# A change to a kernel

A Trainium2 kernel in Tile. Each change is traced through the code before it is run; then its result is given, and at the end why.

## The inputs

From the reference program:

~~~python
kernel_name = 'mk_seq_preln_d1_jaxref_r8_6f34af'
~~~

The reference program's inputs, by name, type and shape:

~~~text
L0_attn_x: float32 [4, 512, 256]
L0_attn_W_in: float32 [256, 256]
L0_attn_b_in: float32 [256]
L0_attn_W_gx: float32 [8, 32, 16]
L0_attn_b_gx: float32 [8, 16]
L0_attn_W_ga: float32 [8, 32, 16]
L0_attn_b_ga: float32 [8, 16]
L0_attn_a_real: float32 [128]
L0_attn_a_imag: float32 [128]
L0_attn_W_out: float32 [256, 256]
L0_attn_b_out: float32 [256]
L0_ffn_gate_w: float32 [32, 256]
L0_ffn_w11: float32 [32, 128, 256]
L0_ffn_w33: float32 [32, 128, 256]
L0_ffn_w22: float32 [32, 256, 128]
L0_ffn_sw1: float32 [256, 256]
L0_ffn_sw2: float32 [256, 256]
L0_ffn_sw3: float32 [256, 256]
~~~

## The kernel

This version passes the check below.

~~~python
import math
from contextlib import ExitStack
import concourse.bass as bass
import concourse.tile as tile
from concourse import mybir
from concourse.masks import make_identity
from concourse._compat import with_exitstack
F32 = mybir.dt.float32
AF = mybir.ActivationFunctionType
ALU = mybir.AluOpType
AX = mybir.AxisListType
PSUM = bass.MemoryType.PSUM
DRAM = bass.MemoryType.DRAM
P = 128
B, T, D = 4, 512, 256
KC = D // P
E, INTER = 32, 128
NSH = 2
G, TOPK_G, TOPK = 8, 4, 6
EPG = E // G
ROUTE_SCALE = 2.5
NT = T // P
EC = 4
CH = 32
NCH = T // CH
LN_EPS = 1e-5
TWO_PI = 2.0 * math.pi
MAGIC = 1.5 * 2.0**23
C_BIN, C_BGX, C_BGA, C_AR, C_AI, C_BOUT, NVEC = 0, 2, 3, 4, 5, 6, 8
@with_exitstack
def kernel_body(ctx, tc, x, w_in, w_gx, w_ga, vecs, w_out, gate, w11, w33, w22, sw1, sw3, sw2, out):
    nc = tc.nc
    V, A, PE, GP, SP = nc.vector, nc.scalar, nc.tensor, nc.gpsimd, nc.sync
    const = ctx.enter_context(tc.tile_pool(name="const", bufs=1))
    wts = ctx.enter_context(tc.tile_pool(name="wts", bufs=1))
    tmp = ctx.enter_context(tc.tile_pool(name="tmp", bufs=1))
    act2 = ctx.enter_context(tc.tile_pool(name="act2", bufs=2))
    ffn = ctx.enter_context(tc.tile_pool(name="ffn", bufs=2))
    small = ctx.enter_context(tc.tile_pool(name="small", bufs=2))
    dram = ctx.enter_context(tc.tile_pool(name="dram", bufs=2, space=DRAM))
    ps_a = ctx.enter_context(tc.tile_pool(name="ps_a", bufs=2, space=PSUM))
    ps_gu = ctx.enter_context(tc.tile_pool(name="ps_gu", bufs=2, space=PSUM))
    ps_y = ctx.enter_context(tc.tile_pool(name="ps_y", bufs=1, space=PSUM))
    def load_x(b):
        t = act2.tile([P, KC, T], F32, tag="x", name=f"x_{b}")
        SP.dma_start(out=t, in_=x[:, b])
        return t
    xs = {0: load_x(0)}
    vec = const.tile([P, NVEC], F32, name="vec")
    SP.dma_start(out=vec, in_=vecs)
    win_sb = const.tile([P, KC, D], F32, name="win_sb")
    SP.dma_start(out=win_sb, in_=w_in.rearrange("(k p) m -> p k m", p=P))
    nh, hi, hj = w_gx.shape
    hpk = nh // KC
    gws = []
    for name, w in (("wgx_sb", w_gx), ("wga_sb", w_ga)):
        t = const.tile([P, KC, hpk * hj], F32, name=name)
        GP.memset(t, 0.0)
        wv = w.rearrange("(k h) i j -> h i k j", k=KC)
        for h in range(hpk):
            SP.dma_start(out=t[h * hi : (h + 1) * hi, :, h * hj : (h + 1) * hj], in_=wv[h])
        gws.append(t)
    wgx_sb, wga_sb = gws
    wout_sb = const.tile([P, KC, D], F32, name="wout_sb")
    SP.dma_start(out=wout_sb, in_=w_out.rearrange("(k p) m -> p k m", p=P))
    gate_sb = const.tile([P, KC, E], F32, name="gate_sb")
    SP.dma_start(out=gate_sb, in_=gate)
    experts = []
    def load_experts(n, srcs, name):
        t1 = wts.tile([P, n, KC, INTER], F32, name=f"w1_{name}")
        t3 = wts.tile([P, n, KC, INTER], F32, name=f"w3_{name}")
        t2 = wts.tile([P, n, D], F32, name=f"w2_{name}")
        for t, s in zip((t1, t3, t2), srcs):
            SP.dma_start(out=t, in_=s)
        for i in range(n):
            experts.append((t1[:, i], t3[:, i], t2[:, i]))
    load_experts(NSH, (sw1, sw3, sw2), "sh")
    xs[1] = load_x(1)
    for c in range(E // EC):
        cut = slice(c * EC, (c + 1) * EC)
        load_experts(EC, (w11[:, cut], w33[:, cut], w22[:, cut]), f"e{c}")
    ident = const.tile([P, P], F32, name="ident")
    make_identity(nc, ident)
    ones = const.tile([P, P], F32, name="ones")
    V.memset(ones, 1.0 / D)
    eps = const.tile([P, 1], F32, name="eps")
    V.memset(eps, LN_EPS)
    keep = const.tile([P, T], F32, name="keep")
    V.memset(keep, 1.0)
    V.memset(keep.rearrange("p (c s) -> p c s", s=CH)[:, :, 0:1], 0.0)
    grp = const.tile([P, NT, G + 8 - TOPK_G], F32, name="grp")
    V.memset(grp, -1.0)
    cand = const.tile([P, NT, E + 8 - TOPK], F32, name="cand")
    V.memset(cand, -3.0)
    aim = const.tile([P, 1], F32, name="aim")
    V.tensor_scalar(aim, vec[:, C_AI : C_AI + 1], 1.0 / TWO_PI, None, ALU.mult)
    ar = vec[:, C_AR : C_AR + 1]
    sp_u = const.tile([P, 1], F32, name="sp_u")
    V.scalar_tensor_tensor(sp_u, ar, -1.0, ar, ALU.mult, ALU.max)
    A.activation(sp_u, sp_u, AF.Exp, scale=-1.0)
    sp_s = const.tile([P, 1], F32, name="sp_s")
    V.tensor_scalar(sp_s, sp_u, 2.0, None, ALU.add)
    V.reciprocal(sp_s, sp_s)
    V.tensor_mul(sp_s, sp_s, sp_u)
    sp_q = const.tile([P, 1], F32, name="sp_q")
    V.tensor_mul(sp_q, sp_s, sp_s)
    sp_p = const.tile([P, 1], F32, name="sp_p")
    V.memset(sp_p, 1.0 / 17.0)
    for n in (15, 13, 11, 9, 7, 5, 3, 1):
        V.tensor_scalar(sp_p, sp_p, sp_q, 1.0 / n, ALU.mult, ALU.add)
    V.tensor_mul(sp_p, sp_p, sp_s)
    sp_m = const.tile([P, 1], F32, name="sp_m")
    V.tensor_scalar(sp_m, ar, 0.0, None, ALU.max)
    V.scalar_tensor_tensor(sp_m, sp_p, 2.0, sp_m, ALU.mult, ALU.add)
    hlog = const.tile([P, 1], F32, name="hlog")
    V.tensor_scalar(hlog, sp_m, -4.0, None, ALU.mult)
    def layernorm(dst, src, b, which):
        mean = ps_a.tile([P, T], F32, tag="a", name=f"mean{which}_{b}")
        for k in range(KC):
            PE.matmul(mean, ones, src[:, k], start=(k == 0), stop=(k == KC - 1))
        for k in range(KC):
            V.tensor_tensor(dst[:, k], src[:, k], mean, ALU.subtract)
        sq = tmp.tile([P, KC, T], F32, tag="sq", name=f"sq{which}_{b}")
        A.activation(sq, dst, AF.Square)
        var = ps_a.tile([P, T], F32, tag="a", name=f"var{which}_{b}")
        for k in range(KC):
            PE.matmul(var, ones, sq[:, k], start=(k == 0), stop=(k == KC - 1))
        rstd = sq[:, 0]
        A.activation(rstd, var, AF.Sqrt, bias=eps)
        V.reciprocal(rstd, rstd)
        for k in range(KC):
            V.tensor_mul(dst[:, k], dst[:, k], rstd)
    def attention(b):
        def t512(tag):
            return tmp.tile([P, T], F32, tag=tag, name=f"{tag}_{b}")
        def fraction(dst, src, k):
            V.tensor_scalar(k, src, MAGIC, MAGIC, ALU.add, ALU.subtract)
            V.tensor_sub(dst, src, k)
        def sincos(s, c, turns):
            A.activation(c, turns, AF.Sin, scale=math.pi)
            A.activation(s, turns, AF.Sin, scale=TWO_PI)
            A.activation(c, c, AF.Square)
            V.tensor_scalar(c, c, -2.0, 1.0, ALU.mult, ALU.add)
        xb = xs[b]
        xn = tmp.tile([P, KC, T], F32, tag="xn", name=f"xn_{b}")
        layernorm(xn, xb, b, 1)
        xh = tmp.tile([P, KC, T], F32, tag="xh", name=f"xh_{b}")
        for m in range(KC):
            ph = ps_a.tile([P, T], F32, tag="a", name=f"ph_{b}_{m}")
            for k in range(KC):
                PE.matmul(ph, win_sb[:, k, m * P : (m + 1) * P], xn[:, k], start=(k == 0), stop=(k == KC - 1))
            A.activation(xh[:, m], ph, AF.Identity, bias=vec[:, C_BIN + m : C_BIN + m + 1])
        gx, ga = t512("gx"), t512("ga")
        for g, w, col in ((ga, wga_sb, C_BGA), (gx, wgx_sb, C_BGX)):
            pg = ps_a.tile([P, T], F32, tag="a", name=f"pg_{b}_{col}")
            half = w.shape[2]
            for k in range(KC):
                PE.matmul(pg[k * half : (k + 1) * half], w[:, k], xh[:, k], start=True, stop=True)
            A.activation(g, pg, AF.Sigmoid, bias=vec[:, col : col + 1])
        th, kk, s, c = t512("th"), t512("kk"), t512("s"), t512("c")
        V.tensor_scalar(th, ga, aim, None, ALU.mult)
        fraction(th, th, kk)
        ph = t512("ph")
        V.tensor_tensor_scan(ph, keep, th, 0.0, ALU.mult, ALU.add)
        phc = ph.rearrange("p (c s) -> p c s", s=CH)
        ck = small.tile([P, NCH], F32, tag="ck", name=f"ck_{b}")
        cs = small.tile([P, NCH], F32, tag="cs", name=f"cs_{b}")
        co = small.tile([P, NCH + 1], F32, tag="co", name=f"co_{b}")
        V.tensor_copy(cs, phc[:, :, CH - 1])
        fraction(cs, cs, ck)
        V.memset(co[:, 0:1], 0.0)
        V.tensor_tensor_scan(co[:, 1:], keep[:, 1 : NCH + 1], cs, 0.0, ALU.mult, ALU.add)
        V.tensor_tensor(phc, phc, co[:, :NCH].unsqueeze(2).to_broadcast([P, NCH, CH]), ALU.add)
        fraction(ph, ph, kk)
        sincos(s, c, th)
        sphi, cphi = t512("sphi"), t512("cphi")
        sincos(sphi, cphi, ph)
        u, r = kk, th
        A.activation(u, ga, AF.Tanh, scale=hlog)
        V.tensor_scalar(r, u, -1.0, 1.0, ALU.mult, ALU.add)
        V.reciprocal(r, r)
        V.scalar_tensor_tensor(u, u, 2.0, r, ALU.mult, ALU.mult)
        mag = t512("mag")
        V.tensor_scalar(mag, u, 1.0, None, ALU.add)
        V.scalar_tensor_tensor(u, u, 2.0, u, ALU.add, ALU.mult)
        V.scalar_tensor_tensor(r, u, 1.0, s, ALU.add, ALU.mult)
        V.tensor_mul(s, r, s)
        zr, zi = t512("zr"), t512("zi")
        V.scalar_tensor_tensor(zr, s, 2.0, u, ALU.mult, ALU.subtract)
        V.scalar_tensor_tensor(zi, r, -2.0, c, ALU.mult, ALU.mult)
        A.activation(s, zr, AF.Square)
        A.activation(c, zi, AF.Square)
        V.scalar_tensor_tensor(s, s, 1e-30, c, ALU.max, ALU.add)
        A.activation(s, s, AF.Sqrt)
        V.tensor_add(s, s, zr)
        wr, wi = zr, zi
        A.activation(wr, s, AF.Sqrt, scale=0.5)
        V.reciprocal(r, wr)
        V.scalar_tensor_tensor(wi, zi, 0.5, r, ALU.mult, ALU.mult)
        V.tensor_mul(wr, wr, gx)
        V.tensor_mul(wi, wi, gx)
        V.tensor_mul(r, wr, cphi)
        V.tensor_mul(u, wi, sphi)
        V.tensor_add(r, r, u)
        V.tensor_mul(wi, wi, cphi)
        V.tensor_mul(wr, wr, sphi)
        V.tensor_sub(wi, wi, wr)
        wr = r
        xr, xi = xh[:, 0], xh[:, 1]
        yr, yi = s, c
        V.tensor_mul(yr, wr, xr)
        V.tensor_mul(u, wi, xi)
        V.tensor_sub(yr, yr, u)
        V.tensor_mul(yi, wr, xi)
        V.tensor_mul(u, wi, xr)
        V.tensor_add(yi, yi, u)
        gr, gi = zr, zi
        V.tensor_tensor_scan(gr, mag, yr, 0.0, ALU.mult, ALU.add)
        V.tensor_tensor_scan(gi, mag, yi, 0.0, ALU.mult, ALU.add)
        h = tmp.tile([P, KC, T], F32, tag="xn", name=f"h_{b}")
        V.tensor_mul(h[:, 0], gr, cphi)
        V.tensor_mul(u, gi, sphi)
        V.tensor_sub(h[:, 0], h[:, 0], u)
        V.tensor_mul(h[:, 1], gr, sphi)
        V.tensor_mul(u, gi, cphi)
        V.tensor_add(h[:, 1], h[:, 1], u)
        x1 = act2.tile([P, KC, T], F32, tag="x1", name=f"x1_{b}")
        for m in range(KC):
            po = ps_a.tile([P, T], F32, tag="a", name=f"po_{b}_{m}")
            for k in range(KC):
                PE.matmul(po, wout_sb[:, k, m * P : (m + 1) * P], h[:, k], start=(k == 0), stop=(k == KC - 1))
            V.scalar_tensor_tensor(x1[:, m], po, vec[:, C_BOUT + m : C_BOUT + m + 1], xb[:, m], ALU.add, ALU.add)
        xn2 = act2.tile([P, KC, T], F32, tag="xn2", name=f"xn2_{b}")
        layernorm(xn2, x1, b, 2)
        return x1, xn2
    def route(b, xn2):
        def sm(tag, *shape):
            return small.tile([P, *shape], F32, tag=tag, name=f"{tag}_{b}")
        pl = ps_a.tile([P, NT, E], F32, tag="a", name=f"pl_{b}")
        for t in range(NT):
            for k in range(KC):
                PE.matmul(pl[:, t], xn2[:, k, t * P : (t + 1) * P], gate_sb[:, k], start=(k == 0), stop=(k == KC - 1))
        sc = sm("sc", NT, E)
        A.activation(sc, pl, AF.Sigmoid)
        V.tensor_reduce(grp[:, :, :G], sc.rearrange("p t (g e) -> p t g e", e=EPG), AX.X, ALU.max)
        top = sm("top", NT, 8)
        for t in range(NT):
            V.max(out=top[:, t], in_=grp[:, t])
        V.memset(top[:, :, TOPK_G:], -1.0)
        grep = sm("grep", NT, G + 8 - TOPK_G)
        for t in range(NT):
            V.match_replace(out=grep[:, t], in_to_replace=top[:, t], in_values=grp[:, t], imm_value=-2.0)
        gsel = sm("gsel", NT, G)
        V.tensor_scalar(gsel, grep[:, :, :G], -2.0, None, ALU.is_equal)
        gout = sm("gout", NT, G)
        V.tensor_scalar(gout, gsel, -1.0, None, ALU.add)
        def per_expert(v):
            return v.rearrange("p t g -> p (t g)").unsqueeze(2).to_broadcast([P, NT * G, EPG])
        w = sm("w", NT, E)
        wg = w.rearrange("p t (g e) -> p (t g) e", e=EPG)
        V.tensor_tensor(wg, sc.rearrange("p t (g e) -> p (t g) e", e=EPG), per_expert(gsel), ALU.mult)
        V.tensor_tensor(wg, wg, per_expert(gout), ALU.add)
        V.tensor_copy(cand[:, :, :E], w)
        top2 = sm("top2", NT, 8)
        for t in range(NT):
            V.max(out=top2[:, t], in_=cand[:, t])
        V.memset(top2[:, :, TOPK:], -3.0)
        crep = sm("crep", NT, E + 8 - TOPK)
        for t in range(NT):
            V.match_replace(out=crep[:, t], in_to_replace=top2[:, t], in_values=cand[:, t], imm_value=-2.0)
        V.scalar_tensor_tensor(w, crep[:, :, :E], -2.0, sc, ALU.is_equal, ALU.mult)
        den = sm("den", NT)
        V.tensor_reduce(den, w, AX.X, ALU.add)
        V.reciprocal(den, den)
        V.tensor_scalar(den, den, ROUTE_SCALE, None, ALU.mult)
        V.tensor_tensor(w, w, den.unsqueeze(2).to_broadcast([P, NT, E]), ALU.mult)
        pt = ps_a.tile([P, T], F32, tag="a", name=f"pt_{b}")
        for t in range(NT):
            PE.transpose(pt[:E, t * P : (t + 1) * P], w[:, t], ident)
        wT = small.tile([E, T], F32, tag="wT", name=f"wT_{b}")
        A.copy(wT, pt[:E])
        wd = dram.tile([E, T], F32, tag="wd", name=f"wd_{b}")
        SP.dma_start(out=wd, in_=wT)
        return wd
    def moe(b, x1, xn2, wd):
        n = NSH + E
        y = [ps_y.tile([P, T], F32, tag=f"y{m}", name=f"y_{b}_{m}") for m in range(KC)]
        bc = {}
        def down(i, a):
            for m in range(KC):
                PE.matmul(y[m], experts[i][2][:, m * P : (m + 1) * P], a, start=(i == 0), stop=(i == n - 1))
        before = None
        for i in range(n):
            w1, w3, _ = experts[i]
            e = i - NSH
            if e >= 0 and e % EC == 0:
                bc[e // EC] = ffn.tile([P, EC, T], F32, tag="bc", name=f"bc_{b}_{e}")
                SP.dma_start(out=bc[e // EC], in_=wd[e : e + EC].partition_broadcast(P))
            g = ps_gu.tile([P, T], F32, tag="g", name=f"g_{b}_{i}")
            v = ps_gu.tile([P, T], F32, tag="v", name=f"v_{b}_{i}")
            for dst, w in ((g, w1), (v, w3)):
                for k in range(KC):
                    PE.matmul(dst, w[:, k], xn2[:, k], start=(k == 0), stop=(k == KC - 1))
            if before is not None:
                down(*before)
            s = ffn.tile([P, T], F32, tag="silu", name=f"silu_{b}_{i}", bufs=3)
            A.activation(s, g, AF.Silu)
            if e >= 0:
                GP.tensor_tensor(s, s, bc[e // EC][:, e % EC], ALU.mult)
            a = ffn.tile([P, T], F32, tag="act", name=f"act_{b}_{i}")
            V.tensor_tensor(a, v, s, ALU.mult)
            before = (i, a)
        down(*before)
        for m in range(KC):
            o = ffn.tile([P, T], F32, tag="silu", name=f"o_{b}_{m}", bufs=3)
            V.tensor_tensor(o, y[m], x1[:, m], ALU.add)
            SP.dma_start(out=out[:, b, m], in_=o)
    ready = {}
    def front(b):
        x1, xn2 = attention(b)
        ready[b] = (x1, xn2, route(b, xn2))
    front(0)
    for b in range(B):
        if b + 1 < B:
            if b + 1 not in xs:
                xs[b + 1] = load_x(b + 1)
            front(b + 1)
        moe(b, *ready.pop(b))
def kernel(**inputs):
    import numpy as np
    import concourse.bacc as bacc
    from concourse.bass_utils import run_bass_kernel_spmd
    def get(name):
        return np.asarray(inputs[name])
    def attn(name):
        return get("L0_attn_" + name)
    def up(w):
        return w.reshape(-1, INTER, KC, P).transpose(3, 0, 2, 1)
    cols = [attn("b_in").reshape(2, P), attn("b_gx").reshape(1, P), attn("b_ga").reshape(1, P),
            attn("a_real").reshape(1, P), attn("a_imag").reshape(1, P), attn("b_out").reshape(2, P)]
    args = {
        "x": attn("x").reshape(B, T, KC, P).transpose(3, 0, 2, 1),
        "w_in": attn("W_in"),
        "w_gx": attn("W_gx"),
        "w_ga": attn("W_ga"),
        "vecs": np.concatenate(cols, 0).T,
        "w_out": attn("W_out"),
        "gate": get("L0_ffn_gate_w").reshape(E, KC, P).transpose(2, 1, 0),
        "w11": up(get("L0_ffn_w11")),
        "w33": up(get("L0_ffn_w33")),
        "w22": get("L0_ffn_w22").transpose(2, 0, 1),
        "sw1": up(get("L0_ffn_sw1")),
        "sw3": up(get("L0_ffn_sw3")),
        "sw2": get("L0_ffn_sw2").reshape(D, NSH, INTER).transpose(2, 1, 0),
    }
    nc = bacc.Bacc("TRN2", target_bir_lowering=False, num_devices=1)
    arrays, aps = {}, []
    for name, a in args.items():
        a = np.ascontiguousarray(a)
        arrays[f"in_{name}_dram"] = a
        aps.append(nc.dram_tensor(f"in_{name}_dram", a.shape, mybir.dt.from_np(a.dtype), kind="ExternalInput").ap())
    aps.append(nc.dram_tensor("out_dram", (P, B, KC, T), F32, kind="ExternalOutput").ap())
    with tile.TileContext(nc) as tc:
        kernel_body(tc, *aps)
    r = run_bass_kernel_spmd(nc, [arrays], core_ids=[0])
    got = r.results[0]["out_dram"]
    return np.ascontiguousarray(got.transpose(1, 3, 2, 0)).reshape(B, T, D)
~~~

## The check

Each version is built for the chip and then run in the instruction-level simulator with its race detector on. The run must end, and the outputs must be finite and agree with the reference within bounds. A version can fail by a data race, a semaphore race, a deadlock, NaN or inf, wrong values, a read of memory that it has not written, or a refusal by the build. The simulator fills memory that was never written with NaN and refuses most reads of bytes that still belong to an earlier tile. Tile gives a tile its slot at its first write; tiles of one tag take their slots in the order in which the code first writes them, while other ready work may be reordered; a deadlock over slots is found when the kernel is built.

## Change 1, to the kernel above

~~~diff
--- before.py
+++ after.py
@@ -6,11 +6,14 @@
 from concourse.masks import make_identity
 from concourse._compat import with_exitstack
 F32 = mybir.dt.float32
+I32 = mybir.dt.int32
 AF = mybir.ActivationFunctionType
 ALU = mybir.AluOpType
 AX = mybir.AxisListType
+ET = mybir.EngineType
 PSUM = bass.MemoryType.PSUM
 DRAM = bass.MemoryType.DRAM
+SYNC_DEP = mybir.DependencyInfo(mybir.DependencyClass.Sync, mybir.DependencyReason.DATA)
 P = 128
 B, T, D = 4, 512, 256
 KC = D // P
@@ -27,6 +30,15 @@
 TWO_PI = 2.0 * math.pi
 MAGIC = 1.5 * 2.0**23
 C_BIN, C_BGX, C_BGA, C_AR, C_AI, C_BOUT, NVEC = 0, 2, 3, 4, 5, 6, 8
+BPG = 4
+NG = B // BPG
+CAP = BPG * T
+ROWS = E * CAP
+NTILE = (TOPK * CAP - E) // P + E
+NTILE += NTILE % 2
+W_COL, D_COL, ROW = D, D + E, D + 2 * E
+NPART = TOPK + 1
+FAR = 1048576.0
 @with_exitstack
 def kernel_body(ctx, tc, x, w_in, w_gx, w_ga, vecs, w_out, gate, w11, w33, w22, sw1, sw3, sw2, out):
     nc = tc.nc
@@ -36,18 +48,20 @@
     tmp = ctx.enter_context(tc.tile_pool(name="tmp", bufs=1))
     act2 = ctx.enter_context(tc.tile_pool(name="act2", bufs=2))
     ffn = ctx.enter_context(tc.tile_pool(name="ffn", bufs=2))
-    small = ctx.enter_context(tc.tile_pool(name="small", bufs=2))
-    dram = ctx.enter_context(tc.tile_pool(name="dram", bufs=2, space=DRAM))
+    small = ctx.enter_context(tc.tile_pool(name="small", bufs=1))
+    dram = ctx.enter_context(tc.tile_pool(name="dram", bufs=1, space=DRAM))
     ps_a = ctx.enter_context(tc.tile_pool(name="ps_a", bufs=2, space=PSUM))
-    ps_gu = ctx.enter_context(tc.tile_pool(name="ps_gu", bufs=2, space=PSUM))
-    ps_y = ctx.enter_context(tc.tile_pool(name="ps_y", bufs=1, space=PSUM))
+    ps_m = ctx.enter_context(tc.tile_pool(name="ps_m", bufs=1, space=PSUM))
     def load_x(b):
-        t = act2.tile([P, KC, T], F32, tag="x", name=f"x_{b}")
+        t = tmp.tile([P, KC, T], F32, tag="x", name=f"x_{b}")
         SP.dma_start(out=t, in_=x[:, b])
         return t
     xs = {0: load_x(0)}
     vec = const.tile([P, NVEC], F32, name="vec")
     SP.dma_start(out=vec, in_=vecs)
+    bout = const.tile([1, D], F32, name="bout")
+    SP.dma_start(out=bout.rearrange("o (c p) -> o c p", p=P), in_=vecs[:, C_BOUT:].rearrange("(o p) c -> o c p", o=1),
+                 allow_slow_non_contiguous=True)
     win_sb = const.tile([P, KC, D], F32, name="win_sb")
     SP.dma_start(out=win_sb, in_=w_in.rearrange("(k p) m -> p k m", p=P))
     nh, hi, hj = w_gx.shape
@@ -65,33 +79,60 @@
     SP.dma_start(out=wout_sb, in_=w_out.rearrange("(k p) m -> p k m", p=P))
     gate_sb = const.tile([P, KC, E], F32, name="gate_sb")
     SP.dma_start(out=gate_sb, in_=gate)
-    experts = []
-    def load_experts(n, srcs, name):
-        t1 = wts.tile([P, n, KC, INTER], F32, name=f"w1_{name}")
-        t3 = wts.tile([P, n, KC, INTER], F32, name=f"w3_{name}")
-        t2 = wts.tile([P, n, D], F32, name=f"w2_{name}")
-        for t, s in zip((t1, t3, t2), srcs):
-            SP.dma_start(out=t, in_=s)
-        for i in range(n):
-            experts.append((t1[:, i], t3[:, i], t2[:, i]))
-    load_experts(NSH, (sw1, sw3, sw2), "sh")
-    xs[1] = load_x(1)
-    for c in range(E // EC):
-        cut = slice(c * EC, (c + 1) * EC)
-        load_experts(EC, (w11[:, cut], w33[:, cut], w22[:, cut]), f"e{c}")
+    s1 = wts.tile([P, NSH, KC, INTER], F32, name="s1")
+    s3 = wts.tile([P, NSH, KC, INTER], F32, name="s3")
+    s2 = wts.tile([P, NSH, D], F32, name="s2")
+    for t, s in ((s1, sw1), (s3, sw3), (s2, sw2)):
+        SP.dma_start(out=t, in_=s)
     ident = const.tile([P, P], F32, name="ident")
     make_identity(nc, ident)
     ones = const.tile([P, P], F32, name="ones")
-    V.memset(ones, 1.0 / D)
+    V.memset(ones, 1.0)
     eps = const.tile([P, 1], F32, name="eps")
     V.memset(eps, LN_EPS)
     keep = const.tile([P, T], F32, name="keep")
     V.memset(keep, 1.0)
     V.memset(keep.rearrange("p (c s) -> p c s", s=CH)[:, :, 0:1], 0.0)
+    before = const.tile([P, P], F32, name="before")
+    GP.affine_select(out=before, in_=ones, pattern=[[1, P]], compare_op=ALU.is_gt, fill=0.0, base=0, channel_multiplier=-1)
+    part = const.tile([P, 1], F32, name="part")
+    GP.iota(part, pattern=[[0, 1]], base=0, channel_multiplier=1, allow_small_or_imprecise_dtypes=True)
+    enum = const.tile([P, E], F32, name="enum")
+    GP.iota(enum, pattern=[[1, E]], base=0, channel_multiplier=0, allow_small_or_imprecise_dtypes=True)
+    left = const.tile([P, NT, E], F32, name="left")
+    GP.iota(left, pattern=[[0, NT], [-CAP, E]], base=ROWS, channel_multiplier=0, allow_small_or_imprecise_dtypes=True)
     grp = const.tile([P, NT, G + 8 - TOPK_G], F32, name="grp")
     V.memset(grp, -1.0)
     cand = const.tile([P, NT, E + 8 - TOPK], F32, name="cand")
     V.memset(cand, -3.0)
+    xg = [dram.tile([ROWS, ROW], F32, name=f"xg_{g}") for g in range(NG)]
+    zz = [dram.tile([NPART * CAP, D], F32, name=f"zz_{g}") for g in range(NG)]
+    blank = const.tile([P, ROW], F32, name="blank")
+    V.memset(blank, 0.0)
+    V.memset(blank[:, D_COL:], FAR)
+    fills = []
+    for g in range(NG):
+        fills.append(SP.dma_start(
+            out=xg[g].rearrange("(e c) d -> c e d", c=CAP)[:P],
+            in_=blank.unsqueeze(1).to_broadcast([P, E, ROW])))
+    puts = [[] for _ in range(NG)]
+    sums = [[] for _ in range(NG)]
+    def unordered(inst, earlier, key):
+        if earlier:
+            tc.declare_no_dep(inst.ins, group=key, reason="rows are distinct")
+        tc.add_to_no_dep_group(key, inst.ins)
+        earlier.append(inst)
+    def after(inst, others):
+        for o in others:
+            tc.add_manual_dep(inst.ins, o.ins.name, SYNC_DEP, reason="rows of a table")
+    w13 = wts.tile([P, E, KC, 2, INTER], F32, name="w13")
+    w2 = wts.tile([P, E, D], F32, name="w2")
+    for c in range(E // EC):
+        cut = slice(c * EC, (c + 1) * EC)
+        for e in range(c * EC, (c + 1) * EC):
+            SP.dma_start(out=w13[:, e, :, 0], in_=w11[:, e])
+            SP.dma_start(out=w13[:, e, :, 1], in_=w33[:, e])
+        SP.dma_start(out=w2[:, cut], in_=w22[:, cut])
     aim = const.tile([P, 1], F32, name="aim")
     V.tensor_scalar(aim, vec[:, C_AI : C_AI + 1], 1.0 / TWO_PI, None, ALU.mult)
     ar = vec[:, C_AR : C_AR + 1]
@@ -115,21 +156,22 @@
     hlog = const.tile([P, 1], F32, name="hlog")
     V.tensor_scalar(hlog, sp_m, -4.0, None, ALU.mult)
     def layernorm(dst, src, b, which):
-        mean = ps_a.tile([P, T], F32, tag="a", name=f"mean{which}_{b}")
+        st = small.tile([P, NT, 6], F32, tag="st", name=f"st{which}_{b}")
+        mv = small.tile([P, NT, 2], F32, tag="mv", name=f"mv{which}_{b}")
+        rstd = small.tile([P, NT], F32, tag="rstd", name=f"rstd{which}_{b}")
+        for j in range(NT):
+            V.bn_stats(st[:, j], src[j])
+            V.bn_aggr(mv[:, j], st[:, j])
+        A.activation(rstd, mv[:, :, 1], AF.Sqrt, bias=eps)
+        V.reciprocal(rstd, rstd)
+        for j in range(NT):
+            V.tensor_scalar(dst[j], src[j], mv[:, j, 0:1], rstd[:, j : j + 1], ALU.subtract, ALU.mult)
+    def to_features(dst, src, b, which):
         for k in range(KC):
-            PE.matmul(mean, ones, src[:, k], start=(k == 0), stop=(k == KC - 1))
-        for k in range(KC):
-            V.tensor_tensor(dst[:, k], src[:, k], mean, ALU.subtract)
-        sq = tmp.tile([P, KC, T], F32, tag="sq", name=f"sq{which}_{b}")
-        A.activation(sq, dst, AF.Square)
-        var = ps_a.tile([P, T], F32, tag="a", name=f"var{which}_{b}")
-        for k in range(KC):
-            PE.matmul(var, ones, sq[:, k], start=(k == 0), stop=(k == KC - 1))
-        rstd = sq[:, 0]
-        A.activation(rstd, var, AF.Sqrt, bias=eps)
-        V.reciprocal(rstd, rstd)
-        for k in range(KC):
-            V.tensor_mul(dst[:, k], dst[:, k], rstd)
+            pt = ps_a.tile([P, T], F32, tag="a", name=f"pt{which}_{b}_{k}")
+            for j in range(NT):
+                PE.transpose(pt[:, j * P : (j + 1) * P], src[j][:, k * P : (k + 1) * P], ident)
+            A.copy(dst[:, k], pt)
     def attention(b):
         def t512(tag):
             return tmp.tile([P, T], F32, tag=tag, name=f"{tag}_{b}")
@@ -141,9 +183,19 @@
             A.activation(s, turns, AF.Sin, scale=TWO_PI)
             A.activation(c, c, AF.Square)
             V.tensor_scalar(c, c, -2.0, 1.0, ALU.mult, ALU.add)
-        xb = xs[b]
-        xn = tmp.tile([P, KC, T], F32, tag="xn", name=f"xn_{b}")
-        layernorm(xn, xb, b, 1)
+        xb = xs.pop(b)
+        x1 = act2.tile([P, NT, D], F32, tag="x1", name=f"x1_{b}")
+        for q in range(NT // 2):
+            pt = ps_a.tile([P, 2, D], F32, tag="a", name=f"px_{b}_{q}")
+            for i in range(2):
+                j = 2 * q + i
+                for k in range(KC):
+                    PE.transpose(pt[:, i, k * P : (k + 1) * P], xb[:, k, j * P : (j + 1) * P], ident)
+            A.copy(x1[:, 2 * q : 2 * q + 2], pt)
+        xnt = tmp.tile([P, NT, D], F32, tag="f1", name=f"xnt_{b}")
+        layernorm([xnt[:, j] for j in range(NT)], [x1[:, j] for j in range(NT)], b, 1)
+        xn = tmp.tile([P, KC, T], F32, tag="f2", name=f"xn_{b}")
+        to_features(xn, [xnt[:, j] for j in range(NT)], b, 1)
         xh = tmp.tile([P, KC, T], F32, tag="xh", name=f"xh_{b}")
         for m in range(KC):
             ph = ps_a.tile([P, T], F32, tag="a", name=f"ph_{b}_{m}")
@@ -180,7 +232,7 @@
         V.tensor_scalar(r, u, -1.0, 1.0, ALU.mult, ALU.add)
         V.reciprocal(r, r)
         V.scalar_tensor_tensor(u, u, 2.0, r, ALU.mult, ALU.mult)
-        mag = t512("mag")
+        mag = ga
         V.tensor_scalar(mag, u, 1.0, None, ALU.add)
         V.scalar_tensor_tensor(u, u, 2.0, u, ALU.add, ALU.mult)
         V.scalar_tensor_tensor(r, u, 1.0, s, ALU.add, ALU.mult)
@@ -217,25 +269,27 @@
         gr, gi = zr, zi
         V.tensor_tensor_scan(gr, mag, yr, 0.0, ALU.mult, ALU.add)
         V.tensor_tensor_scan(gi, mag, yi, 0.0, ALU.mult, ALU.add)
-        h = tmp.tile([P, KC, T], F32, tag="xn", name=f"h_{b}")
+        h = tmp.tile([P, KC, T], F32, tag="f1", name=f"h_{b}")
         V.tensor_mul(h[:, 0], gr, cphi)
         V.tensor_mul(u, gi, sphi)
         V.tensor_sub(h[:, 0], h[:, 0], u)
         V.tensor_mul(h[:, 1], gr, sphi)
         V.tensor_mul(u, gi, cphi)
         V.tensor_add(h[:, 1], h[:, 1], u)
-        x1 = act2.tile([P, KC, T], F32, tag="x1", name=f"x1_{b}")
-        for m in range(KC):
-            po = ps_a.tile([P, T], F32, tag="a", name=f"po_{b}_{m}")
-            for k in range(KC):
-                PE.matmul(po, wout_sb[:, k, m * P : (m + 1) * P], h[:, k], start=(k == 0), stop=(k == KC - 1))
-            V.scalar_tensor_tensor(x1[:, m], po, vec[:, C_BOUT + m : C_BOUT + m + 1], xb[:, m], ALU.add, ALU.add)
-        xn2 = act2.tile([P, KC, T], F32, tag="xn2", name=f"xn2_{b}")
-        layernorm(xn2, x1, b, 2)
-        return x1, xn2
-    def route(b, xn2):
-        def sm(tag, *shape):
-            return small.tile([P, *shape], F32, tag=tag, name=f"{tag}_{b}")
+        for q in range(NT // 2):
+            po = ps_a.tile([P, 2, D], F32, tag="a", name=f"po_{b}_{q}")
+            for i in range(2):
+                j = 2 * q + i
+                for k in range(KC):
+                    PE.matmul(po[:, i], h[:, k, j * P : (j + 1) * P], wout_sb[:, k], start=(k == 0), stop=False)
+                PE.matmul(po[:, i], ones[0:1], bout, start=False, stop=True)
+            V.tensor_tensor(x1[:, 2 * q : 2 * q + 2], po, x1[:, 2 * q : 2 * q + 2], ALU.add)
+        return x1
+    counts = {}
+    def route(b, xn2, row):
+        g, first = divmod(b, BPG)
+        def sm(tag, *shape, dt=F32):
+            return small.tile([P, *shape], dt, tag=tag, name=f"{tag}_{b}")
         pl = ps_a.tile([P, NT, E], F32, tag="a", name=f"pl_{b}")
         for t in range(NT):
             for k in range(KC):
@@ -269,63 +323,224 @@
         for t in range(NT):
             V.match_replace(out=crep[:, t], in_to_replace=top2[:, t], in_values=cand[:, t], imm_value=-2.0)
         V.scalar_tensor_tensor(w, crep[:, :, :E], -2.0, sc, ALU.is_equal, ALU.mult)
+        sel = sm("sel", NT, E)
+        V.tensor_scalar(sel, crep[:, :, :E], -2.0, None, ALU.is_equal)
+        cnt = small.tile([P, NT + 1, E], F32, tag="cnt", name=f"cnt_{b}", bufs=2)
+        if first:
+            V.tensor_copy(cnt[:, 0], counts[b - 1][:, NT])
+        else:
+            V.memset(cnt[:, 0], 0.0)
+        for t in range(NT):
+            V.tensor_tensor(cnt[:, t + 1], cnt[:, t], sel[:, t], ALU.add)
+        counts[b] = cnt
+        pr = ps_a.tile([P, NT, E], F32, tag="a", name=f"pr_{b}")
+        PE.matmul(pr, before, sel, start=True, stop=False)
+        PE.matmul(pr, ones, cnt[:, :NT], start=False, stop=True)
+        v = sm("v", NT, E)
+        V.tensor_tensor(v, left, pr, ALU.subtract)
+        V.tensor_tensor(v, v, sel, ALU.mult)
+        tv = sm("tv", NT, 8)
+        for t in range(NT):
+            V.max(out=tv[:, t], in_=v[:, t])
+        pos = sm("pos", NT, 8, dt=I32)
+        V.tensor_scalar(pos, tv, -1.0, float(ROWS), ALU.mult, ALU.add)
         den = sm("den", NT)
         V.tensor_reduce(den, w, AX.X, ALU.add)
         V.reciprocal(den, den)
         V.tensor_scalar(den, den, ROUTE_SCALE, None, ALU.mult)
-        V.tensor_tensor(w, w, den.unsqueeze(2).to_broadcast([P, NT, E]), ALU.mult)
-        pt = ps_a.tile([P, T], F32, tag="a", name=f"pt_{b}")
-        for t in range(NT):
-            PE.transpose(pt[:E, t * P : (t + 1) * P], w[:, t], ident)
-        wT = small.tile([E, T], F32, tag="wT", name=f"wT_{b}")
-        A.copy(wT, pt[:E])
-        wd = dram.tile([E, T], F32, tag="wd", name=f"wd_{b}")
-        SP.dma_start(out=wd, in_=wT)
-        return wd
-    def moe(b, x1, xn2, wd):
-        n = NSH + E
-        y = [ps_y.tile([P, T], F32, tag=f"y{m}", name=f"y_{b}_{m}") for m in range(KC)]
-        bc = {}
-        def down(i, a):
-            for m in range(KC):
-                PE.matmul(y[m], experts[i][2][:, m * P : (m + 1) * P], a, start=(i == 0), stop=(i == n - 1))
-        before = None
-        for i in range(n):
-            w1, w3, _ = experts[i]
-            e = i - NSH
-            if e >= 0 and e % EC == 0:
-                bc[e // EC] = ffn.tile([P, EC, T], F32, tag="bc", name=f"bc_{b}_{e}")
-                SP.dma_start(out=bc[e // EC], in_=wd[e : e + EC].partition_broadcast(P))
-            g = ps_gu.tile([P, T], F32, tag="g", name=f"g_{b}_{i}")
-            v = ps_gu.tile([P, T], F32, tag="v", name=f"v_{b}_{i}")
-            for dst, w in ((g, w1), (v, w3)):
+        V.tensor_tensor(row[:, :, W_COL:D_COL], w, den.unsqueeze(2).to_broadcast([P, NT, E]), ALU.mult)
+        ki = sm("ki", NT, E)
+        for t in range(NT):
+            V.tensor_tensor_scan(ki[:, t], ones[:, :E], sel[:, t], 0.0, ALU.mult, ALU.add)
+        for t in range(NT):
+            V.tensor_scalar(row[:, t, D_COL:], ki[:, t], float(CAP), tokens[first * NT + t], ALU.mult, ALU.add)
+        for t in range(NT):
+            for k in range(TOPK):
+                i = GP.indirect_dma_start(
+                    out=xg[g][:, :], out_offset=bass.IndirectOffsetOnAxis(ap=pos[:, t, k : k + 1], axis=0),
+                    in_=row[:, t], in_offset=None, bounds_check=ROWS - 1, oob_is_err=False)
+                unordered(i, puts[g], f"puts{g}")
+                after(i, [fills[g]])
+    tokens = []
+    for t in range(BPG * NT):
+        c = const.tile([P, 1], F32, name=f"token{t}")
+        V.tensor_scalar(c, part, float(t * P - CAP), None, ALU.add)
+        tokens.append(c)
+    def shared(b, x1, xn2):
+        g, first = divmod(b, BPG)
+        a = tmp.tile([P, NSH, T], F32, tag="f1", name=f"sa_{b}")
+        for i in range(NSH):
+            pg = ps_m.tile([P, T], F32, tag="gu", name=f"sg_{b}_{i}", bufs=2)
+            pu = ps_m.tile([P, T], F32, tag="gu", name=f"su_{b}_{i}", bufs=2)
+            for dst, w in ((pg, s1), (pu, s3)):
                 for k in range(KC):
-                    PE.matmul(dst, w[:, k], xn2[:, k], start=(k == 0), stop=(k == KC - 1))
-            if before is not None:
-                down(*before)
-            s = ffn.tile([P, T], F32, tag="silu", name=f"silu_{b}_{i}", bufs=3)
-            A.activation(s, g, AF.Silu)
-            if e >= 0:
-                GP.tensor_tensor(s, s, bc[e // EC][:, e % EC], ALU.mult)
-            a = ffn.tile([P, T], F32, tag="act", name=f"act_{b}_{i}")
-            V.tensor_tensor(a, v, s, ALU.mult)
-            before = (i, a)
-        down(*before)
-        for m in range(KC):
-            o = ffn.tile([P, T], F32, tag="silu", name=f"o_{b}_{m}", bufs=3)
-            V.tensor_tensor(o, y[m], x1[:, m], ALU.add)
-            SP.dma_start(out=out[:, b, m], in_=o)
-    ready = {}
+                    PE.matmul(dst, w[:, i, k], xn2[:, k], start=(k == 0), stop=(k == KC - 1))
+            A.activation(a[:, i], pg, AF.Silu)
+            V.tensor_tensor(a[:, i], pu, a[:, i], ALU.mult)
+        for q in range(NT // 2):
+            py = ps_m.tile([P, 2, D], F32, tag="y", name=f"sy_{b}_{q}", bufs=2)
+            for i in range(2):
+                j = 2 * q + i
+                for k in range(NSH):
+                    PE.matmul(py[:, i], a[:, k, j * P : (j + 1) * P], s2[:, k], start=(k == 0), stop=(k == NSH - 1))
+            V.tensor_tensor(x1[:, 2 * q : 2 * q + 2], py, x1[:, 2 * q : 2 * q + 2], ALU.add)
+        at = TOPK * CAP + first * T
+        SP.dma_start(out=zz[g][at : at + T].rearrange("(j p) d -> p j d", p=P), in_=x1)
     def front(b):
-        x1, xn2 = attention(b)
-        ready[b] = (x1, xn2, route(b, xn2))
-    front(0)
-    for b in range(B):
+        x1 = attention(b)
         if b + 1 < B:
-            if b + 1 not in xs:
-                xs[b + 1] = load_x(b + 1)
-            front(b + 1)
-        moe(b, *ready.pop(b))
+            xs[b + 1] = load_x(b + 1)
+        row = act2.tile([P, NT, ROW], F32, tag="row", name=f"row_{b}", bufs=1)
+        layernorm([row[:, j, :D] for j in range(NT)], [x1[:, j] for j in range(NT)], b, 2)
+        xn2 = tmp.tile([P, KC, T], F32, tag="f2", name=f"xn2_{b}")
+        to_features(xn2, [row[:, j, :D] for j in range(NT)], b, 2)
+        route(b, xn2, row)
+        shared(b, x1, xn2)
+    def tables(g):
+        def sm(tag, *shape, dt=F32):
+            return small.tile([P, *shape], dt, tag=tag, name=f"{tag}_{g}", bufs=1)
+        pc = ps_a.tile([P, E], F32, tag="a", name=f"pc_{g}")
+        PE.matmul(pc, ones, counts[(g + 1) * BPG - 1][:, NT], start=True, stop=True)
+        n, nt, cum, base = sm("tn", E), sm("tnt", E), sm("tcum", E), sm("tbase", E)
+        V.tensor_copy(n, pc)
+        V.tensor_scalar(nt, n, 1.0 / P, (P - 1) / (2.0 * P), ALU.mult, ALU.add)
+        V.tensor_scalar(nt, nt, MAGIC, MAGIC, ALU.add, ALU.subtract)
+        V.tensor_tensor_scan(cum, ones[:, :E], nt, 0.0, ALU.mult, ALU.add)
+        V.tensor_sub(base, cum, nt)
+        le, ec = sm("tle", E), sm("tec", 1)
+        V.tensor_scalar(le, cum, part, 0.0, ALU.is_le, ALU.add, accum_out=ec)
+        V.tensor_scalar(ec, ec, float(E - 1), None, ALU.min)
+        oh, jk, bt, nn = sm("toh", E), sm("tjk", E), sm("tbt", 1), sm("tnn", 1)
+        V.scalar_tensor_tensor(jk, enum, ec, base, ALU.is_equal, ALU.mult, accum_out=bt)
+        V.scalar_tensor_tensor(oh, enum, ec, n, ALU.is_equal, ALU.mult, accum_out=nn)
+        off, lim, col = sm("toff", 1), sm("tlim", 1), sm("tcol", 3)
+        V.tensor_sub(off, part, bt)
+        V.tensor_scalar(off, off, float(P), None, ALU.mult)
+        V.tensor_scalar(lim, nn, float(-P), 0.0, ALU.add, ALU.max)
+        V.tensor_tensor(lim, lim, off, ALU.min)
+        V.tensor_copy(col[:, 0:1], ec)
+        V.tensor_scalar(col[:, 1:2], ec, float(CAP), lim, ALU.mult, ALU.add)
+        V.tensor_sub(col[:, 2:3], off, lim)
+        pt = ps_a.tile([P, P], F32, tag="a", name=f"ptt_{g}")
+        PE.transpose(pt[:3], col, ident)
+        reg = small.tile([3, P], I32, tag="treg", name=f"treg_{g}", bufs=1)
+        V.tensor_copy(reg, pt[:3])
+        dg = sm("tdg", 2, P)
+        V.tensor_scalar(dg[:, 0], ident, col[:, 0:1], None, ALU.mult)
+        V.tensor_scalar(dg[:, 1], ident, col[:, 2:3], None, ALU.mult)
+        pb = ps_a.tile([P, 2, P], F32, tag="a", name=f"pb_{g}")
+        PE.matmul(pb, ones, dg, start=True, stop=True)
+        et, had = sm("tet", P), sm("thad", P)
+        V.tensor_copy(et, pb[:, 0])
+        V.tensor_scalar(had, pb[:, 1], part, FAR, ALU.is_gt, ALU.mult)
+        return reg, et, had
+    NR = 8
+    def moe(g, reg, et, had):
+        regs = {}
+        def number(t, which, engine, most):
+            c, i = divmod(t, NR)
+            if (c, which) not in regs:
+                _, regs[c, which] = nc.values_load_multi_w_load_instructions(
+                    reg[which : which + 1, c * NR : (c + 1) * NR], engines=[engine], min_val=0, max_val=most,
+                    skip_runtime_bounds_check_because="both are clamped where they are computed")
+            return regs[c, which][i]
+        st = {}
+        def read(p):
+            rows = ffn.tile([P, 2, ROW], F32, tag="rows", name=f"rows_{g}_{p}", bufs=3)
+            for i in range(2):
+                d = SP.dma_start(out=rows[:, i], in_=xg[g][bass.ds(number(2 * p + i, 1, ET.SP, ROWS - P), P), :])
+                after(d, puts[g])
+            st[p] = [rows]
+        def spread(p):
+            rows = st[p][0]
+            pt = ps_m.tile([P, 2, KC, P], F32, tag="xt", name=f"pxt_{g}_{p}")
+            for i in range(2):
+                for k in range(KC):
+                    PE.transpose(pt[:, i, k], rows[:, i, k * P : (k + 1) * P], ident)
+            xt = ffn.tile([P, 2, KC, P], F32, tag="xt", name=f"xt_{g}_{p}")
+            A.copy(xt, pt)
+            oh = ffn.tile([P, 2, E], F32, tag="oh", name=f"oh_{g}_{p}")
+            ee = et[:, 2 * p : 2 * p + 2].unsqueeze(2).to_broadcast([P, 2, E])
+            V.tensor_tensor(oh, enum.unsqueeze(1).to_broadcast([P, 2, E]), ee, ALU.is_equal)
+            pick = ffn.tile([P, 2, 2, E], F32, tag="pick", name=f"pick_{g}_{p}")
+            V.tensor_tensor(pick, rows[:, :, D:].rearrange("p i (w e) -> p i w e", e=E),
+                            oh.unsqueeze(2).to_broadcast([P, 2, 2, E]), ALU.mult)
+            cd = ffn.tile([P, 2, 2], F32, tag="cd", name=f"cd_{g}_{p}")
+            V.tensor_reduce(cd, pick, AX.X, ALU.add)
+            place = ffn.tile([P, 2], I32, tag="place", name=f"place_{g}_{p}", bufs=4)
+            V.tensor_tensor(place, cd[:, :, 1], had[:, 2 * p : 2 * p + 2], ALU.add)
+            st[p] = [xt, cd, place]
+        def up(p):
+            xt, cd, place = st[p]
+            gu = ps_m.tile([P, 2, 2, INTER], F32, tag="gu", name=f"gu_{g}_{p}", bufs=2)
+            for i in range(2):
+                e = number(2 * p + i, 0, ET.PE, E - 1)
+                for k in range(KC):
+                    PE.matmul(gu[:, i], xt[:, i, k], w13[:, bass.ds(e, 1), k].rearrange("p o w i -> p (o w i)"),
+                              start=(k == 0), stop=(k == KC - 1))
+            s = ffn.tile([P, 2, INTER], F32, tag="silu", name=f"silu_{g}_{p}")
+            A.activation(s, gu[:, :, 0], AF.Silu)
+            a = ffn.tile([P, 2, INTER], F32, tag="act", name=f"act_{g}_{p}")
+            for i in range(2):
+                V.scalar_tensor_tensor(a[:, i], s[:, i], cd[:, i, 0:1], gu[:, i, 1], ALU.mult, ALU.mult)
+            st[p] = [a, place]
+        def down(p):
+            a, place = st.pop(p)
+            pt = ps_m.tile([P, 2, P], F32, tag="at", name=f"pat_{g}_{p}")
+            for i in range(2):
+                PE.transpose(pt[:, i], a[:, i], ident)
+            at = ffn.tile([P, 2, P], F32, tag="at", name=f"at_{g}_{p}")
+            V.tensor_copy(at, pt)
+            py = ps_m.tile([P, 2, D], F32, tag="y", name=f"y_{g}_{p}", bufs=2)
+            for i in range(2):
+                e = number(2 * p + i, 0, ET.PE, E - 1)
+                PE.matmul(py[:, i], at[:, i], w2[:, bass.ds(e, 1)].rearrange("p o d -> p (o d)"), start=True, stop=True)
+            y = ffn.tile([P, 2, D], F32, tag="ysb", name=f"ysb_{g}_{p}")
+            A.copy(y, py)
+            for i in range(2):
+                s = GP.indirect_dma_start(
+                    out=zz[g][: TOPK * CAP], out_offset=bass.IndirectOffsetOnAxis(ap=place[:, i : i + 1], axis=0),
+                    in_=y[:, i], in_offset=None, bounds_check=TOPK * CAP - 1, oob_is_err=False)
+                unordered(s, sums[g], f"sums{g}")
+        n = NTILE // 2
+        for p in range(n + 2):
+            if p == 0:
+                read(0)
+                read(1)
+            if p + 2 < n:
+                read(p + 2)
+            if p < n:
+                spread(p)
+            if 0 <= p - 1 < n:
+                up(p - 1)
+            if 0 <= p - 2 < n:
+                down(p - 2)
+    def combine(g):
+        for first in range(BPG):
+            b = g * BPG + first
+            o = tmp.tile([P, KC, T], F32, tag="f2", name=f"o_{b}")
+            for j in range(NT):
+                at = first * T + j * P
+                z = ffn.tile([P, NPART, D], F32, tag="z", name=f"z_{b}_{j}", bufs=1)
+                d = SP.dma_start(out=z, in_=zz[g].rearrange("(k t) d -> t k d", k=NPART)[at : at + P])
+                after(d, sums[g])
+                acc = ffn.tile([P, D], F32, tag="acc", name=f"acc_{b}_{j}")
+                V.tensor_reduce(acc, z.rearrange("p k d -> p d k"), AX.X, ALU.add)
+                pt = ps_a.tile([P, KC, P], F32, tag="a", name=f"pz_{b}_{j}")
+                for k in range(KC):
+                    PE.transpose(pt[:, k], acc[:, k * P : (k + 1) * P], ident)
+                A.copy(o[:, :, j * P : (j + 1) * P], pt)
+            SP.dma_start(out=out[:, b], in_=o)
+    def fronts(g):
+        for b in range(g * BPG, (g + 1) * BPG):
+            front(b)
+        return tables(g)
+    ready = fronts(0)
+    for g in range(NG):
+        then = fronts(g + 1) if g + 1 < NG else None
+        moe(g, *ready)
+        combine(g)
+        ready = then
 def kernel(**inputs):
     import numpy as np
     import concourse.bacc as bacc
~~~

### Trace

1. Hunks in order.
- Constants: CAP=2048, ROWS=65536, NG=1, NTILE=(12288-32)//128+32=127, made 128; ROW=320, NPART=7.
- Pools: `small` and `dram` go to bufs=1; `ps_m` replaces `ps_gu`/`ps_y`; tag "x" moves to `tmp`.
- `bout` [1,256] is loaded by a strided DMA.
- Weights become `s1,s3,s2,w13,w2`; `ones` becomes 1.0; new `before, part, enum, left, blank`; DRAM `xg`, `zz`; `fills`.
- `layernorm` uses `bn_stats`; `to_features` is new.
- `attention` goes token-major; tags "f1","f2"; `mag = ga`; bias by matmul.
- `route` gains ranks and a scatter into `xg`; `shared, tables, combine` are new, and `moe` is rewritten.

2. PSUM banks: "a" 2; "gu" 2 ([P,512] fp32 is one bank, as is [P,2,2,128]); "y" 2; "xt" 1; "at" 1. Total 8 of 8, which fits.

3. SBUF bytes per partition.
- wts: s1,s3,s2 6144; w13 32·2·2·128·4=65536; w2 32768. Sum 104448.
- tmp: x, f1, f2, xh 16384; gx, ga, th, kk, s, c, ph, sphi, cphi, zr, zi 11·2048=22528. Sum 38912.
- act2: x1 8192; row 5120. Sum 13312.
- ffn: rows 7680, xt 4096, oh 512, pick 1024, cd 64, place 128, silu 2048, act 2048, at 2048, ysb 4096, z 7168, acc 2048. Sum 32960.
- const: vec 32, bout 1024, win 2048, gates 1024, wout 2048, gate_sb 256, ident/ones/before 1536, keep 2048, enum 128, left 512, grp 192, cand 544 (padded 576), blank 1280, 25 [P,1] tiles at 32 = 800. Sum 13504.
- small: ck/cs/co 224, st/mv/rstd 160, sc 512, top 128, grep 192, gsel/gout 256, w 512, top2 128, crep 576, sel 512, cnt 1280, v 512, tv/pos 256, den 32, ki 512 = 5792; tables: seven [P,32] 896, six small 192, treg 512, tdg 1024, tet/thad 1024 = 3648. Sum 9440.
- Total 212576. The Trainium skill, SBUF page, gives about 208 KiB usable (about 212,800 bytes). That leaves a few hundred bytes: it fits, narrowly.

4. Slots. "f1" runs xnt, h, sa; "f2" runs xn, xn2, later o. Each tile's readers precede the next tile's first write and need nothing later. `x` for b+1 is loaded after `attention(b)`, whose transposes were its only readers. `mag = ga` is written after `Tanh` read `ga`. "gu" in `shared`: pg0, pu0, then pg1 waits on the Silu of pg0, pu1 on the multiply. `cnt` has 2 slots, and b copies from b-1. In `moe`, trip 0 reads 0,1,2 into three "rows" slots; trip 1's read(3) takes slot 0, freed by spread(0). `place` lives from spread(p) to down(p), three at once in four slots. `cd` lives to up(p), two in two. Last trips: p=64 runs up(63), down(62); p=65 runs down(63). No cycle.

5. Accumulation. `po[:,0]` finishes its three matmuls before `po[:,1]` starts with `start=True`, so the cleared bits harm nothing; `gu`, `py` follow the same sequence. The bias matmul has `ones[0:1]` and `bout` both at partition 0, output 128 partitions, `start=False` onto bits set by k=0.

6. Ranks. `before[p,j]`=1 for j>p; `pr[m]` = sel of earlier partitions in the tile plus the partition sum of `cnt[:, t]`. That is the rank r. v=ROWS−CAP·e−r ≥ 1 for selected; the top six give pos=CAP·e+r in ascending e. Rows are distinct, so `declare_no_dep` is sound. `ki` counts 1..6; destination ki·2048+t·128−2048+p lies in 0..12287, and the shared part sits at 12288 and up.

7. Tables. nt=round(n/128+127/256): n=0→0, n=1→0.504→1, n=128→1.496→1, n=129→2; this is the ceiling. The tile sum is at most 127, below 128. lim=min(max(n−128,0),off). For an expert with n=300: off 0,128,256; lim 0,128,172; the last tile skips partitions below 84 through `had`. For surplus tiles ec=31, off−lim≥128, so all rows get FAR, unless n31=0, where the first surplus tile has off=lim=0 and reads `blank` rows whose D_COL is FAR. The bounds check 12287 drops them. Every `zz` row is written once.

8. Does `read` touch unwritten `xg` rows? The window is e·2048+lim .. +127. For n≥128 it ends at n−1 at most, all scattered; for n<128 it covers rows 0..127, written by `fills` (`[:P]`). `after(d, puts[g])` orders it behind the scatters, which are ordered behind the fill by `after(i, [fills[g]])`. Blank weights are 0, so values stay finite. A question remains: the checker may treat a register-offset read as covering the whole of `xg`, most of it never written; the Trainium skill does not say.

9. `after` calls `add_manual_dep(inst.ins, o.ins.name, …)`. Were the direction reversed, the edge would oppose the tracked dependency and form a cycle; the argument order, waiting instruction first, is used consistently in all three calls.

10. `zz` ordering. `shared` writes rows 12288 and up; scatters write `[: TOPK * CAP]`, disjoint. `combine` reads both: tracked read-after-write on the tile plus `after(d, sums[g])`. `row` (bufs=1) and `pos` are rewritten only after release by their scatter readers.

11. Operands. GpSimd touches no PSUM. Each vector op has at most one PSUM tensor input: `left,pr`; `s,gu`; `pu,a`. Cast writes to int32 go to SBUF, with exact integers below 2^24 (FAR·2+12287 included). `col[:, 1:2]` uses two fp32 pointer scalars. Indirect DMAs are on GpSimd as required. Moving sizes: `dg` 256, `w13` slice 256, `w2` slice 256. The register offsets on `w13`/`w2` are on the moving operand; the Trainium skill does not say whether fp32 matmul accepts this.

12. Accumulators. `tensor_scalar(le, cum, part, 0.0, is_le, add, accum_out=ec)` sums the flags: experts finished at or before tile p, the intended index. `bt`, `nn` assume an add reduction from `scalar_tensor_tensor`; the builder lines are left out. `bn_aggr` supplies mean and variance over 256 elements, read at columns 0 and 1.

13. Registers. `number` loads 8 values per chunk, 16 chunks on SP and 16 on PE. PE uses a chunk in up(p) and down(p), so two chunks overlap: at most 16 live if loads stay near their uses. All loads become ready once `reg` is written; if they are hoisted, 128 values would be live per engine and allocation could fail. The Trainium skill does not say how many registers exist.

14. Weighing. No fault follows from the printed lines. The open risks are at build: the narrow SBUF margin, register pressure, new builder calls. The riskiest new access is the dynamic read of `xg`, closed by the `lim` clamp, `fills` over `[:P]` and `after(d, puts[g])`. The forecast is a pass, with a build refusal as the next most likely result.

Verdict before the run: it passes the check (chance of passing: 52 in 100).

### Result

The version passed the check.

## Why change 1 passed

A near version deadlocked:

~~~text
DeadlockException: Deadlock detected!
Tile cnt_1_869 (needed by I-870, InstTensorCopy from kernel.py::330) is waiting for a slot of tag 'cnt' of pool 'small' (bufs=1); all of that tag's slots are held by cnt_0_504.
Tile row_2_1158 (needed by I-1172, InstTensorScalarPtr from kernel.py::168) is waiting for a slot of tag 'row' of pool 'act2' (bufs=1); all of that tag's slots are held by row_1_793.
If the tiles on a line above must be live at the same time, raise bufs= for their tag or give some of them another tag.
  line 578, in kernel: with tile.TileContext(nc) as tc:
~~~

From that version to this one:

~~~diff
--- before.py
+++ after.py
@@ -326,5 +326,5 @@
         sel = sm("sel", NT, E)
         V.tensor_scalar(sel, crep[:, :, :E], -2.0, None, ALU.is_equal)
-        cnt = sm("cnt", NT + 1, E)
+        cnt = small.tile([P, NT + 1, E], F32, tag="cnt", name=f"cnt_{b}", bufs=2)
         if first:
             V.tensor_copy(cnt[:, 0], counts[b - 1][:, NT])
~~~

The tightest place is the running count of tokens per expert, a new chain across batches. The change lowers `small` to `bufs=1`, and `route` starts the count of each batch after the first with `V.tensor_copy(cnt[:, 0], counts[b - 1][:, NT])`. That one instruction is the first write of the new `cnt` tile and a read of the previous one, so both tiles are live together.

The rule: a tile gets its slot at its first write, and a slot is freed only after the last access, write or read, of the tile that holds it. The line `cnt = small.tile([P, NT + 1, E], F32, tag="cnt", name=f"cnt_{b}", bufs=2)` gives the second slot. Two suffice: batch 2 takes the slot of batch 0, whose last reader is batch 1's copy.

The near version wrote `cnt = sm("cnt", NT + 1, E)` and inherited the pool's single slot. The copy I-870 waited for a slot for `cnt_1_869`, held by `cnt_0_504`, which that same copy had to read before its release. The `row` line is likely a consequence: `row_1_793` is held until batch 1's scatters, whose `pos` depends on `cnt` through `pr`, so `row_2_1158` never gets the slot. Tile found this while building, so no program existed. The passing version keeps `row` at `bufs=1`, since its scatters complete. The pass is a simulator result; the chip was not run.

The trace in hindsight. Step 4 decided it: "`cnt` has 2 slots, and b copies from b-1". Step 11 is false in "`col[:, 1:2]` uses two fp32 pointer scalars": `float(CAP)` is an immediate, `ec` is the tensor input, and `lim` is the one pointer scalar. Step 3 pads `cand` and `crep` from 544 to 576 bytes, though 544 is already a multiple of the 32 bytes it uses elsewhere; on that unit the margin is 64 bytes wider. Steps 8 and 9 rested on guesses about the checker and the argument order of `add_manual_dep`, step 12 on left-out builder lines. The pass settles, for build and simulator, the open doubts: SBUF space, register pressure from `number`, register offsets on `w13` and `w2`, the dynamic read of `xg`, and the add reduction into `bt` and `nn`.

To carry over. When a change lowers a pool to `bufs=1` and adds a value carried from one loop trip to the next, check every tag where one instruction reads the old tile and first writes the new one: that tag needs two slots.
